# A change to a kernel

A Trainium2 kernel in raw Bass. Each change is traced through the code before it is run; then its result is given, and at the end why.

## The inputs

From the reference program:

~~~python
kernel_name = 'mk_flamingo_gated_d2_seqx_r4_4ac92a'
~~~

The reference program's inputs, by name, type and shape:

~~~text
x: float32 [8, 256, 256]
ctx_1024: float32 [8, 120, 256]
mask_Bx1xS2_bk0: bool [8, 1, 120]
mask_SxS2_fk0: float32 [256, 120]
mask_BxS2_bf0: bool [8, 120]
g_xattn: float32 [2]
g_ffn: float32 [2]
L0_xattn_Wq: float32 [256, 256]
L0_xattn_bq: float32 [256]
L0_xattn_Wk: float32 [256, 256]
L0_xattn_bk: float32 [256]
L0_xattn_Wv: float32 [256, 256]
L0_xattn_bv: float32 [256]
L0_xattn_Wo: float32 [256, 256]
L0_xattn_bo: float32 [256]
L0_ffn_Wq: float32 [16, 64, 256]
L0_ffn_Wk: float32 [16, 64, 256]
L0_ffn_Wv: float32 [8, 64, 256]
L0_ffn_Ws: float32 [16, 8, 256]
L0_ffn_Wd: float32 [16, 8, 256]
L0_ffn_Wo: float32 [8, 256, 64]
L1_xattn_W_q: float32 [256, 256]
L1_xattn_b_q: float32 [256]
L1_xattn_W_k: float32 [256, 256]
L1_xattn_b_k: float32 [256]
L1_xattn_W_v: float32 [256, 256]
L1_xattn_b_v: float32 [256]
L1_xattn_W_o: float32 [256, 256]
L1_xattn_b_o: float32 [256]
L1_ffn_Wg: float32 [256, 12]
L1_ffn_Wup: float32 [12, 256, 1024]
L1_ffn_bup: float32 [12, 1024]
L1_ffn_Wdown: float32 [12, 1024, 256]
L1_ffn_bdown: float32 [12, 256]
~~~

## The kernel

This version passes the check below. Parts that the changes do not touch are left out, as marked.

~~~python
from contextlib import ExitStack
import numpy as np
import concourse.bass as bass
from concourse import mybir
from concourse.alu_op_type import AluOpType as ALU
ACT = mybir.ActivationFunctionType
AX_X = mybir.AxisListType.X
F32 = mybir.dt.float32
F16 = mybir.dt.float16
BF16 = mybir.dt.bfloat16
I32 = mybir.dt.int32
U8 = mybir.dt.uint8
P = 128
# ... lines 14 to 21 left out
B, SQ, D = 8, 256, 256
# ... lines 23 to 28 left out
TILES = B * SQ // P
TPB = SQ // P
# ... lines 31 to 47 left out
    last = None
# ... lines 49 to 51 left out
        last = pe.matmul(out, lhs[1], rhs[0], start=False, stop=(n == len(terms) - 1))
# ... lines 53 to 76 left out
SETUP_BANKS = 4
STRAIGHT_AFTER = 11
def setup_stage(nc, a, s):
    with ExitStack() as ctx:
# ... lines 81 to 92 left out
        ps = ctx.enter_context(nc.psum_tensor("setup_psum", [P, SETUP_BANKS + 1, 512], F32))
# ... lines 94 to 130 left out
        def _(act):
# ... lines 132 to 140 left out
            for g, (_, dst, _) in enumerate(groups):
                act.wait_ge(transposed, g + 1)
                act.activation(flat(dst[0]), ps[:, g % SETUP_BANKS, :], ACT.Copy, scale=SPLIT).then_inc(hi_made, 1)
# ... lines 144 to 152 left out
        def _(pool):
# ... lines 154 to 174 left out
            pool.dma_start(s.bdown[:], a["L1_ffn_bdown"]).then_inc(small_loaded, 16)
            pool.dma_start(s.causal[:], a["mask_SxS2_fk0"].rearrange("(t p) k -> p t k", p=P)).then_inc(small_loaded, 16)
        @block.tensor
        def _(pe):
            pe.wait_ge(ident_made, 1)
            for g, (src, _, load) in enumerate(groups):
# ... lines 181 to 183 left out
                for j in range(4):
                    last = pe.transpose(ps[:, g % SETUP_BANKS, j * P:(j + 1) * P], src[j], s.ident[:])
                last.then_inc(transposed, 1)
            pe.wait_ge(small_loaded, 16 * SMALL_LOADS)
            pe.transpose(ps[:, SETUP_BANKS, 0:8], rows[:], s.ident[0:8, 0:8])
            pe.transpose(ps[:, SETUP_BANKS, 8:8 + E1 * 8], rowsu[:], s.ident[0:E1 * 8, 0:E1 * 8]).then_inc(transposed, 1)
        @block.vector
        def _(dve):
# ... lines 192 to 194 left out
            for g, (_, dst, _) in enumerate(groups):
# ... lines 196 to 200 left out
                dve.scalar_tensor_tensor(flat(dst[1]), ps[:, g % SETUP_BANKS, :], SPLIT, flat(dst[0]),
# ... lines 202 to 210 left out
            for w, scale in enumerate((1.0, DK ** -0.5)):
                dve.tensor_scalar(both(s.bqk[:])[:, :, w], both(ps[:, SETUP_BANKS, 0:8])[:, :, w], scale, None, ALU.mult)
            dve.tensor_reduce(s.odd_of[:], s.head_of[:].rearrange("p (j i) -> p i j", i=2), AX_X, ALU.add)
            dve.tensor_copy(s.bup[:], ps[:, SETUP_BANKS, 8:8 + E1 * 8].rearrange("p (e m) -> p e m", e=E1))
# ... lines 215 to 262 left out
def xattn_stage(nc, a, s, layer):
    t = f"x{layer}_"
    w = (s.w0, s.w1)[layer]
    with ExitStack() as ctx:
# ... lines 267 to 290 left out
        ps = ctx.enter_context(nc.psum_tensor(t + "ps", [P, 8, 512], F32))
        front, back = ps[:, 0, :], ps[:, 1, :]
        S = lambda u: ps[:, 2 + u % 2, 0:HG * SK].rearrange("p (h k) -> p h k", h=HG)
        PT = lambda u: ps[0:SK, 4 + u % 2, :].rearrange("p (h q) -> p h q", h=HG)
        O = lambda ti: ps[:, 6 + ti, 0:H * (DK + 1)].rearrange("p (h d) -> p h d", h=H)
# ... lines 296 to 512 left out
        def _(dve):
# ... lines 514 to 535 left out
            def evacuate(b, j):
                par = b % 2
                if j in XA_ACT:
                    dve.wait_ge(act_front, len(XA_ACT) * b + XA_ACT.index(j) + 1)
# ... lines 540 to 661 left out
def ffn_stage(nc, a, s):
# ... lines 663 to 668 left out
    with ExitStack() as ctx:
# ... lines 670 to 702 left out
        ps = ctx.enter_context(nc.psum_tensor(t + "ps", [P, 8, 512], F32))
        bank = lambda use: ps[:, USE[use] % 2, :]
        S = lambda h: ps[:, 2 + h % 2, :].rearrange("p (t k) -> p t k", t=TPB)
        PT = lambda h: ps[:, 4 + h % 2, :]
        O = lambda h: ps[:, 6 + (h // 2) % 2, 0:4 * VW].rearrange("p (h t d) -> p h t d", h=2, t=TPB)
# ... lines 708 to 1065 left out
        def _(dve):
# ... lines 1067 to 1148 left out
            def reciprocals(b, hp):
                h = 2 * hp
                dve.wait_ge(pv_done, H * b + h + 2)
                r = rs[hp % 2][:].rearrange("p (h t) -> p h t", h=2)
                dve.reciprocal(r, O(h)[:, :, :, DH]).then_inc(rs_done, 1)
            def back_lo(b, ti):
                use = b, (F_Z, ti)
                dve.wait_ge(act_high, HIGH[use] + 1)
                dve.tensor_tensor(zt[:, 1].rearrange("p c q -> p (c q)"), bank(use),
                                  zt[:, 0].rearrange("p c q -> p (c q)"), ALU.subtract).then_inc(z_done, 1)
            def update(b, ti):
                use, tile = (b, (F_OUT, ti)), TPB * b + ti
                dve.wait_ge(front_ready, USE[use] + 1)
                dve.scalar_tensor_tensor(s.x[:, tile, :], bank(use)[:, 0:D], s.tgu[:, 2:3], s.x[:, tile, :],
                                         ALU.mult, ALU.add).then_inc(out_done, 1)
                dve.wait_ge(out_done, tile + 1)
                tile_stats(dve, chain, s, tile)
            normalised_x(0)
            dve.wait_ge(made, 6)
            chain(dve.tensor_copy(rank16[:], s.rank[:, E1 - E0:E1]))
            for j in range(FF_FRONT - 1):
                if j == 0:
                    low_x(0)
                low(0, j)
                if j == 1:
                    dve.wait_ge(act_high, HIGH[0, (F_GATES, 0)] + 1)
                if j in GATE_STEPS:
                    gate_choice(GATE_STEPS.index(j))
                if j + 1 in VALUE_STEPS:
                    spread_values(0, VALUE_STEPS.index(j + 1))
            for b in range(B + 1):
                for h in range(H):
                    if b < B:
                        maxima(b, h)
                    if h == 0 and b < B - 1:
                        normalised_x(b + 1)
                    earlier(b, h, FF_LAG - 1, pt_part)
                    if h % 2 == 1:
                        if h >= 5 and b < B:
                            reciprocals(b, (h - 5) // 2)
                        elif h < 5 and b >= 1:
                            reciprocals(b - 1, (h - 5) // 2 + H // 2)
                    if h == 0 and b < B:
                        low(b, FF_FRONT - 1)
                    if h >= 1 and b < B - 1:
                        if h == 1:
                            low_x(b + 1)
                        low(b + 1, h - 1)
                    if b >= 1:
                        for ti in range(TPB):
                            if h == HEADS_STEPS[ti]:
                                heads_lo(b - 1, ti)
                            if h == MASK_STEPS[ti]:
                                spread_masks(b - 1, ti)
                            if h == SPLIT_STEPS[ti]:
                                back_lo(b - 1, ti)
                            if h == UPDATE_STEPS[ti]:
                                update(b - 1, ti)
                    if b < B - 1:
                        if h == GATE_STEPS[0]:
                            dve.wait_ge(act_high, HIGH[b + 1, (F_GATES, 0)] + 1)
                        if h in GATE_STEPS:
                            gate_choice(GATE_STEPS.index(h))
                        if h in VALUE_STEPS:
                            spread_values(b + 1, VALUE_STEPS.index(h))
            rsqrt_all(dve, Chain(dve, s.stage_step, RSQRT_LINKS, 1), s)
GATE_STEPS = [2, 3, 4, 5, 6]
VALUE_STEPS = [10, 11, 12, 13]
HEADS_STEPS = [4, 4]
MASK_STEPS = [7, 8]
M = HID // P
BT = TPB * P
NB = (TOP1 * TILES * P + E1 * (BT - 1)) // BT
CHOICES = TOP1 * TILES
UP_PAIRS = M // 2
LAST_TURN = (NB - 4) // 2
TOKENS = TILES * P
META = 1 + E1
WIDE = 272
RING = 6
# ... lines 1229 to 1234 stand in the diff
              "table_written", "out_based")
EXPERT_SEMS = ("up_hi", "up_split", "down_hi", "down_split", "turned", "xt_split", "u_ready",
               "h_gelu", "h_hi", "h_done", "y_ready", "y_done")
LOAD_SEMS = (*(f"{n}{i}" for n in ("u_loaded", "d_loaded", "y_added") for i in range(2)),
             *(f"x_loaded{i}" for i in range(RING)))
def run_blocks(eng, slot):
    for j in range(3):
        slot(j, j % 2, j // 2)
    with eng.Fori(1, LAST_TURN) as i:
        slot(2 * i + 1, 1, i)
        slot(2 * i + 2, 0, i + 1)
    for j in range(2 * LAST_TURN + 1, NB):
        slot(j, j % 2, j // 2)
def moe_stage(nc, a, s, out):
    t = "m_"
    rows_in = s.rows_in
    with ExitStack() as ctx:
        sb = lambda name, shape, dt=F32: ctx.enter_context(nc.sbuf_tensor(t + name, shape, dt))
        sems = {name: ctx.enter_context(nc.semaphore(t + name))
                for name in (*ROUTE_SEMS, *EXPERT_SEMS, *LOAD_SEMS)}
        sem = lambda name: sems[name]
        row_of = sb("row_of", [P, COLUMNS], I32)
        expert_of = sb("expert_of", [1, NB], I32)
        with ExitStack() as work:
            buf = lambda name, shape, dt=F32: work.enter_context(nc.sbuf_tensor(t + name, shape, dt))
            two = lambda name, shape, dt=F32: [buf(f"{name}{i}", shape, dt) for i in range(2)]
            uraw, draw = two("uraw", [P, C, HID]), two("draw", [P, M, D])
            us, dsp = two("us", [P, 2, C, HID], F16), two("ds", [P, 2, M, D], F16)
            xg = [buf(f"xg{i}", [P, TPB, WIDE]) for i in range(RING)]
            xt = two("xt", [P, 2, C, BT], F16)
            ps = work.enter_context(nc.psum_tensor(t + "ps", [P, 8, 512], F32))
            bue = two("bue", [P, M])
            weights = ExpertWeights(a, s, sem, uraw, draw, us, dsp, bue, expert_of)
            ident16 = buf("ident16", [P, P], F16)
            route(nc, s, t, sem, ps, xt, xg, rows_in, row_of, expert_of, weights, ident16, out)
            run_experts(nc, s, t, sem, work, ps, xg, xt, rows_in, row_of, ident16, out, weights)
def gather_rows(pool, j, sem, xg, rows_in, row_of):
    for ti in range(TPB):
        column = j * TPB + ti
        pool.indirect_dma_start(xg[j % RING][:, ti, :], None, rows_in[:, :],
                                bass.IndirectOffsetOnAxis(row_of[:, column:column + 1], 0)).then_inc(sem(f"x_loaded{j % RING}"), 16)
class ExpertWeights:
    def __init__(self, a, s, sem, uraw, draw, us, dsp, bue, expert_of):
        self.a, self.s, self.expert_of = a, s, expert_of
        self.uraw, self.draw, self.us, self.dsp, self.bue = uraw, draw, us, dsp, bue
        self.u_loaded = [sem(f"u_loaded{i}") for i in range(2)]
        self.d_loaded = [sem(f"d_loaded{i}") for i in range(2)]
        self.up_hi, self.up_split = sem("up_hi"), sem("up_split")
        self.down_hi, self.down_split = sem("down_hi"), sem("down_split")
        self.u_ready, self.y_ready = sem("u_ready"), sem("y_ready")
    def load_up(self, sp, j, par, turn=0, first=False):
        e = sp.value_load(self.expert_of[0:1, bass.ds(j, 1)], min_val=0, max_val=E1 - 1)
        if not first:
            sp.wait_ge(self.up_split, j + 1)
        sp.dma_start(self.uraw[par][:],
                     self.a["L1_ffn_Wup"][bass.ds(e, 1)].rearrange("o (c p) h -> (o p) c h", p=P)).then_inc(self.u_loaded[par], 16)
    def load_down(self, sp, j, par, turn=0, first=False):
        e = sp.value_load(self.expert_of[0:1, bass.ds(j, 1)], min_val=0, max_val=E1 - 1)
        if not first:
            sp.wait_ge(self.down_split, j + 1)
        sp.dma_start(self.draw[par][:],
                     self.a["L1_ffn_Wdown"][bass.ds(e, 1)].rearrange("o (m p) d -> (o p) m d", p=P)).then_inc(self.d_loaded[par], 16)
    def split_up_hi(self, act, j, par, turn, first=False):
        act.wait_ge(self.u_loaded[par], 16 * (turn + 1))
        if not first:
            act.wait_ge(self.u_ready, UP_PAIRS * (j + 1))
        act.activation(self.us[par][:, 0], self.uraw[par][:], ACT.Copy, scale=SPLIT).then_inc(self.up_hi, 1)
    def split_down_hi(self, act, j, par, turn, first=False):
        act.wait_ge(self.d_loaded[par], 16 * (turn + 1))
        if not first:
            act.wait_ge(self.y_ready, TPB * (j + 1))
        act.activation(self.dsp[par][:, 0], self.draw[par][:], ACT.Copy, scale=SPLIT).then_inc(self.down_hi, 1)
    def split_up_lo(self, dve, j, par, turn=0):
        e = dve.value_load(self.expert_of[0:1, bass.ds(j, 1)], min_val=0, max_val=E1 - 1)
        dve.tensor_copy(self.bue[par][:].unsqueeze(1), self.s.bup[:, bass.ds(e, 1), :])
        dve.wait_ge(self.up_hi, j + 1)
        dve.scalar_tensor_tensor(self.us[par][:, 1], self.uraw[par][:], SPLIT, self.us[par][:, 0],
                                 ALU.mult, ALU.subtract).then_inc(self.up_split, 1)
    def split_down_lo(self, dve, j, par, turn=0):
        dve.wait_ge(self.down_hi, j + 1)
        dve.scalar_tensor_tensor(self.dsp[par][:, 1], self.draw[par][:], SPLIT, self.dsp[par][:, 0],
                                 ALU.mult, ALU.subtract).then_inc(self.down_split, 1)
def route(nc, s, t, sem, ps, xt, xg, rows_in, row_of, expert_of, weights, ident16, out):
    xn_ready, xn_hi, xn_split = sem("xn_ready"), sem("xn_hi"), sem("xn_split")
    tr_ready, tr_done = sem("tr_ready"), sem("tr_done")
    gate_done = sem("gate_done")
    cw_exp, cwt_ready, cwt_done, b_ready, b_done = (
        sem("cw_exp"), sem("cwt_ready"), sem("cwt_done"), sem("b_ready"), sem("b_done"))
    dve_step = sem("dve_step")
    cw_ready, shifted = sem("cw_ready"), sem("shifted")
    masks_made = sem("masks_made")
    sel_ready = sem("sel_ready")
    counted = sem("counted")
    experts_ready = sem("experts_ready")
    hot_ready, map_ready, map_done = sem("hot_ready"), sem("map_ready"), sem("map_done")
    table_written, out_based = sem("table_written"), sem("out_based")
    with ExitStack() as prep:
        sb = lambda name, shape, dt=F32: prep.enter_context(nc.sbuf_tensor(t + name, shape, dt))
        two = lambda name, shape, dt=F32: [sb(f"{name}{i}", shape, dt) for i in range(2)]
        xn = sb("xn", [P, TILES, WIDE])
        limbs = xn[:].bitcast(F16)[:, :, 0:2 * D].rearrange("p t (l d) -> p t l d", l=2)
        xf = [xg[AHEAD + i][:, :, 0:D] for i in range(2)]
        token = sb("token", [P, TILES], I32)
        g, work, hit = (sb(n, [P, TILES, E1]) for n in ("g", "work", "hit"))
        chosen = sb("chosen", [P, TOP1, TILES, E1])
        picked = sb("picked", [P, TOP1, TILES, E1])
        sel, cw = sb("sel", [P, TILES, E1]), sb("cw", [P, TILES, E1])
        cw_out = xn[:, :, D + 1:D + META]
        sel16 = sb("sel16", [P, TILES, E1], F16)
        before, ones = sb("before", [P, P], F16), sb("ones", [P, P], F16)
        place = sb("place", [P, TILES, E1])
        top = sb("top", [P, 3, TILES])
        filled, blocks, sums = sb("filled", [P, E1], I32), sb("blocks", [P, E1]), two("sums", [P, SHIFT + E1])
        ends, start = sums[1][:, SHIFT:SHIFT + E1], sb("start", [P, E1])
        slot_f, slot_i = sb("slot_f", [P, CHOICES]), sb("slot_i", [P, CHOICES], I32)
        lane_i, column_i = sb("lane_i", [P, CHOICES], I32), sb("column_i", [P, CHOICES], I32)
        lane_2, column_2 = (sb(n, [P, CHOICES, 2], F16) for n in ("lane_2", "column_2"))
        lanes_i, lanes = sb("lanes_i", [P, P], I32), sb("lanes", [P, P], F16)
        row_i, row_2 = sb("row_i", [P, TILES], I32), sb("row_2", [P, TILES, 2], F16)
        lane_hot = sb("lane_hot", [P, CHOICES, P], F16)
        column_hot = weights.dsp[1][:].rearrange("p l m d -> p (l m d)")[:, 0:CHOICES * COLUMNS].rearrange(
            "p (n k) -> p n k", n=CHOICES)
        nth, nth_f = sb("nth", [1, NB], I32), sb("nth_f", [1, NB])
        past, expert_f = sb("past", [1, NB, E1]), sb("expert_f", [1, NB])
        cwt = sb("cwt", [E1, TILES * P])
        tr = lambda k: ps[:, k % 2, :].bitcast(F16)
        G = ps[:, 2, 0:TILES * E1].rearrange("p (t e) -> p t e", t=TILES)
        RANK = ps[:, 3, 0:TILES * E1].rearrange("p (t e) -> p t e", t=TILES)
# ... lines 1363 to 1369 stand in the diff
            chain = Chain(pool, masks_made)
            chain(pool.tensor_copy(ident16[:], s.ident[:]))
            pool.memset(ones[:], 1.0)
            chain(pool.memset(before[:], 1.0))
            chain(pool.iota(row_i[:], [[P, TILES]], base=1, channel_multiplier=1))
            chain(pool.iota(lanes_i[:], [[1, P]], base=0, channel_multiplier=0))
            pool.tensor_copy(row_2[:], bcast(row_i[:], 2))
            chain(pool.tensor_copy(lanes[:], lanes_i[:]))
            pool.iota(nth[:], [[1, NB]], base=0, channel_multiplier=0)
            pool.memset(xn[:, :, D + META:WIDE], 0.0)
            for i in range(2):
                pool.memset(sums[i][:, 0:SHIFT], 0.0)
            pool.iota(token[:], [[P, TILES]], base=0, channel_multiplier=1)
            pool.affine_select(out=before[:], in_=before[:], compare_op=ALU.is_ge, fill=0.0, base=-1,
                               pattern=[[1, P]], channel_multiplier=-1).then_inc(masks_made, 1)
            pool.wait_ge(table_written, 16)
            pool.wait_ge(map_done, 1)
            for j in range(AHEAD):
                gather_rows(pool, j, sem, xg, rows_in, row_of)
        @block.sync
        def _(sp):
            sp.wait_ge(cw_ready, 1)
            sp.dma_start(rows_in[1:1 + TOKENS, :].rearrange("(t p) d -> p t d", p=P), xn[:]).then_inc(table_written, 16)
            sp.wait_ge(experts_ready, 1)
            for j in range(2):
                weights.load_up(sp, j, j, first=True)
            for j in range(2):
                weights.load_down(sp, j, j, first=True)
            sp.wait_ge(b_done, B)
            sp.dma_start(out.rearrange("b (t p) d -> p (b t) d", p=P), s.x[:]).then_inc(out_based, 16)
        @block.scalar
        def _(act):
            def high_part(k):
                act.wait_ge(xn_ready, k + 1)
                act.activation(limbs[:, TPB * k:TPB * k + TPB, 0, :], xf[k % 2], ACT.Copy, scale=SPLIT).then_inc(xn_hi, 1)
            high_part(0)
            for k in range(B):
                if k + 1 < B:
                    high_part(k + 1)
                act.wait_ge(tr_ready, k + 1)
                if k >= 2:
                    act.wait_ge(gate_done, k - 1)
                act.activation(xt[k % 2][:].rearrange("p l c q -> p (l c q)"), tr(k), ACT.Copy).then_inc(tr_done, 1)
            act.wait_ge(shifted, 1)
            act.activation(work[:], work[:], ACT.Exp).then_inc(cw_exp, 1)
            for q in range(TILES // 4):
                act.wait_ge(cwt_ready, q + 1)
                act.activation(cwt[:, q * 512:(q + 1) * 512], CW_T(q), ACT.Copy).then_inc(cwt_done, 1)
            weights.split_up_hi(act, 0, 0, 0, first=True)
            weights.split_up_hi(act, 1, 1, 0, first=True)
            weights.split_down_hi(act, 0, 0, 0, first=True)
        @block.tensor
        def _(pe):
            def gate(k):
                pe.wait_ge(tr_done, k + 1)
                for ti in range(TPB):
                    last = matmul3(pe, G[:, TPB * k + ti, :],
# ... lines 1427 to 1432 stand in the diff
                if k >= 2:
                    pe.wait_ge(tr_done, k - 1)
                for hl in range(2):
                    for c in range(C):
                        for ti in range(TPB):
                            at = (hl * C + c) * SQ + ti * P
                            last = pe.transpose(tr(k)[:, at:at + P], limbs[:, TPB * k + ti, hl, c * P:(c + 1) * P], ident16[:])
                last.then_inc(tr_ready, 1)
                if k >= 1:
                    gate(k - 1)
            gate(B - 1)
            pe.wait_ge(masks_made, 6)
            pe.wait_ge(sel_ready, 1)
            pe.matmul(RANK, before[:], sel16[:], start=True, stop=False)
            for tile in range(TILES - 1):
                pe.matmul(RANK[:, tile + 1:, :], ones[:], bcast_mid(sel16[:, tile, :], TILES - 1 - tile),
                          start=False, stop=(tile == TILES - 2))
            for tile in range(TILES):
                last = pe.matmul(TOTAL, ones[:], sel16[:, tile, :], start=(tile == 0), stop=(tile == TILES - 1))
            last.then_inc(counted, 1)
            pe.wait_ge(cw_ready, 1)
            for q in range(TILES // 4):
                if q >= 2:
                    pe.wait_ge(cwt_done, q - 1)
# ... lines 1457 to 1476 stand in the diff
            dve.scalar_tensor_tensor(limbs[:, tiles, 1, :], xf[k % 2], SPLIT, limbs[:, tiles, 0, :],
                                     ALU.mult, ALU.subtract).then_inc(xn_split, 1)
        @block.vector
        def _(dve):
            chain = Chain(dve, dve_step)
            dve.sem_inc(weights.up_split, 2)
            dve.sem_inc(weights.down_split, 2)
            for k in range(B):
                if k >= 2:
                    dve.wait_ge(xn_split, k - 1)
                for ti in range(TPB):
                    tile = TPB * k + ti
                    ins = dve.tensor_scalar(xf[k % 2][:, ti, :], s.x[:, tile, :], s.mv[:, tile, 0:1],
                                            s.rstd[:, tile:tile + 1], ALU.subtract, ALU.mult)
                ins.then_inc(xn_ready, 1)
                if k >= 1:
                    lo_part(dve, k - 1)
            lo_part(dve, B - 1)
            dve.wait_ge(gate_done, B)
            chain(dve.tensor_scalar(g[:], G, UNSPLIT, None, ALU.mult))
            src = g[:]
            for r in range(TOP1):
                most = top[:, min(r, 1), :]
                chain(dve.tensor_reduce(most, src, AX_X, ALU.max))
                chain(dve.tensor_tensor(hit[:], src, bcast(most, E1), ALU.is_equal))
                chain(dve.tensor_tensor(hit[:], hit[:], bcast_mid(s.rank[:], TILES), ALU.mult))
                chain(dve.tensor_reduce(top[:, 2, :], hit[:], AX_X, ALU.max))
                chain(dve.tensor_tensor(chosen[:, r], hit[:], bcast(top[:, 2, :], E1), ALU.is_equal))
                if r < TOP1 - 1:
                    chain(dve.scalar_tensor_tensor(work[:], chosen[:, r], MASKED, src, ALU.mult, ALU.add))
                    src = work[:]
            chain(dve.tensor_tensor(sel[:], chosen[:, 0], chosen[:, 1], ALU.add))
            chain(dve.tensor_tensor(sel[:], sel[:], chosen[:, 2], ALU.add))
            dve.tensor_copy(sel16[:], sel[:]).then_inc(sel_ready, 1)
            dve.tensor_tensor(work[:], g[:], bcast(top[:, 0, :], E1), ALU.subtract).then_inc(shifted, 1)
            dve.wait_ge(masks_made, 6)
            dve.tensor_copy(nth_f[:], nth[:])
            dve.tensor_copy(xn[:, :, D].bitcast(I32), token[:])
            dve.wait_ge(cw_exp, 1)
            chain(dve.tensor_tensor(cw[:], work[:], sel[:], ALU.mult))
            chain(dve.tensor_reduce(top[:, 1, :], cw[:], AX_X, ALU.add))
            chain(dve.reciprocal(top[:, 2, :], top[:, 1, :]))
            chain(dve.tensor_scalar(top[:, 2, :], top[:, 2, :], s.tg[:, 3:4], None, ALU.mult))
            dve.tensor_tensor(cw_out, cw[:], bcast(top[:, 2, :], E1), ALU.mult).then_inc(cw_ready, 1)
            dve.wait_ge(counted, 1)
            chain(dve.tensor_scalar(filled[:], TOTAL, float(BT - 1), None, ALU.add))
            chain(dve.tensor_scalar(filled[:], filled[:], BT.bit_length() - 1, None, ALU.logical_shift_right))
            chain(dve.tensor_copy(blocks[:], filled[:]))
            chain(dve.tensor_copy(sums[1][:, SHIFT:], blocks[:]))
            for i, back in enumerate((1, 2, 4, 8)):
                chain(dve.tensor_tensor(sums[i % 2][:, SHIFT:], sums[1 - i % 2][:, SHIFT:],
                                        sums[1 - i % 2][:, SHIFT - back:SHIFT + E1 - back], ALU.add))
            chain(dve.tensor_tensor(start[:], ends, blocks[:], ALU.subtract))
            chain(dve.scalar_tensor_tensor(place[:], bcast_mid(start[:], TILES), float(BT), RANK, ALU.mult, ALU.add))
            chain(dve.tensor_tensor(picked[:].rearrange("p r t e -> p r (t e)"), chosen[:].rearrange("p r t e -> p r (t e)"),
                                    bcast_mid(place[:].rearrange("p t e -> p (t e)"), TOP1), ALU.mult))
            chain(dve.tensor_reduce(slot_f[:], picked[:].rearrange("p r t e -> p (r t) e"), AX_X, ALU.add))
            chain(dve.tensor_copy(slot_i[:], slot_f[:]))
            dve.tensor_scalar(lane_i[:], slot_i[:], P - 1, None, ALU.bitwise_and)
            chain(dve.tensor_scalar(column_i[:], slot_i[:], P.bit_length() - 1, None, ALU.logical_shift_right))
            dve.tensor_copy(lane_2[:], bcast(lane_i[:], 2))
            chain(dve.tensor_copy(column_2[:], bcast(column_i[:], 2)))
            chain(dve.tensor_tensor(past[:], bcast(nth_f[:], E1), bcast_mid(ends[0:1, :], NB), ALU.is_ge))
            chain(dve.tensor_reduce(expert_f[:], past[:], AX_X, ALU.add))
            dve.tensor_scalar(expert_of[:], expert_f[:], float(E1 - 1), None, ALU.min).then_inc(experts_ready, 1)
            spread = lambda ap, k: ap.unsqueeze(2).to_broadcast([P, TILES, k, 2])
            counting = lambda k: lanes[:, 0:2 * k].rearrange("p (k d) -> p k d", d=2).unsqueeze(1).to_broadcast([P, TILES, k, 2])
            for r in range(TOP1):
                group = slice(r * TILES, (r + 1) * TILES)
                into = column_hot[:, group, :].rearrange("p n (k d) -> p n k d", d=2)
                chain(dve.tensor_tensor(into, counting(COLUMNS // 2), spread(column_2[:, group, :], COLUMNS // 2), ALU.is_equal))
                dve.tensor_tensor(lane_hot[:, group, :].rearrange("p n (k d) -> p n k d", d=2),
                                  counting(P // 2), spread(lane_2[:, group, :], P // 2), ALU.is_equal)
                dve.tensor_tensor(into, into, spread(row_2[:], COLUMNS // 2), ALU.mult).then_inc(hot_ready, 1)
            dve.wait_ge(map_ready, 1)
            dve.tensor_copy(row_of[:], MAP).then_inc(map_done, 1)
            dve.wait_ge(experts_ready, 1)
            weights.split_up_lo(dve, 0, 0)
            for q in range(B):
                pair = slice(TPB * q, TPB * q + TPB)
                dve.wait_ge(b_ready, q + 1)
                dve.tensor_tensor(s.x[:, pair, :], s.x[:, pair, :], BASE(q), ALU.add).then_inc(b_done, 1)
def run_experts(nc, s, t, sem, ctx, ps, xg, xt, rows_in, row_of, ident16, out, weights):
# ... lines 1560 to 1576 left out
    U = lambda q: ps[:, q, :].rearrange("p (m k) -> p m k", m=2)
    T = ps[:, UP_PAIRS, :].bitcast(F16)
    Y = lambda ti: ps[:, UP_PAIRS + 1 + ti, 0:D]
# ... lines 1580 to 1712 left out
def build(nc, a, out):
    s = Store()
    with ExitStack() as ctx:
# ... lines 1716 to 1739 left out
        s.bdown = sb("bdown", [E1, D])
# ... lines 1741 to 1785 left out
~~~

## The check

Each version is built for the chip and then run in the instruction-level simulator with its race detector on. The run must end, and the outputs must be finite and agree with the reference within bounds. A version can fail by a data race, a semaphore race, a deadlock, NaN or inf, wrong values, a read of memory that it has not written, or a refusal by the build. The simulator fills memory that was never written with NaN and refuses most reads of bytes that still belong to an earlier tile. The race detector takes semaphore waits and drains, with what follows from them, as order. Queue order serves between TensorE's matmuls and transposes, except in the row-tile case below; on another engine it does not order a compute instruction's write after an earlier compute instruction's read, whatever the distance. It also counts as data races, when nothing orders them, two engines on one PSUM bank and 32-partition quadrant, reads included; two matmuls from different row tiles of one tiling mode into one bank and quadrant; and two Pool instructions in which different Q7 cores both read or both write the same 16 partitions, the cores being counted from each operand's start partition. A wait on an engine's compute instruction covers its earlier compute instructions. Most reads of SBUF or PSUM bytes last written under another tensor's name are refused, padding included.

## Change 1, to the kernel above

~~~diff
--- before.py
+++ after.py
@@ -1229,6 +1229,8 @@
 AHEAD = 3
 COLUMNS = NB * TPB
 SHIFT = 8
+BASE_BANKS = (0, 1, 2, 5, 3, 4, 0, 1)
+BASE_AHEAD = 4
 ROUTE_SEMS = ("xn_ready", "xn_hi", "xn_split", "tr_ready", "tr_done", "gate_done", "cw_exp", "cwt_ready",
               "cwt_done", "b_ready", "b_done", "dve_step", "cw_ready", "shifted", "masks_made",
               "sel_ready", "counted", "experts_ready", "hot_ready", "map_ready", "map_done",
@@ -1363,7 +1365,7 @@
         TOTAL = ps[:, 4, 0:E1]
         CW_T = lambda q: ps[0:E1, 5 + q % 2, :]
         MAP = ps[:, 7, 0:COLUMNS]
-        BASE = lambda q: ps[:, q % 4, :].rearrange("p (t d) -> p t d", t=TPB)
+        BASE = lambda q: ps[:, BASE_BANKS[q], :].rearrange("p (t d) -> p t d", t=TPB)
         block = prep.enter_context(nc.Block())
         @block.gpsimd
         def _(pool):
@@ -1427,6 +1429,14 @@
                                    [(tuple(xt[k % 2][:, hl, c, ti * P:(ti + 1) * P] for hl in range(2)),
                                      tuple(s.wg[:, hl, c, :] for hl in range(2))) for c in range(C)])
                 last.then_inc(gate_done, 1)
+            def base_part(q):
+                pe.wait_ge(cwt_done, 3 if q == 3 else q // 2 + 1)
+                if BASE_BANKS[q] in BASE_BANKS[:q]:
+                    pe.wait_ge(b_done, BASE_BANKS.index(BASE_BANKS[q]) + 1)
+                for ti in range(TPB):
+                    tile = TPB * q + ti
+                    last = pe.matmul(BASE(q)[:, ti, :], cwt[:, tile * P:(tile + 1) * P], s.bdown[:], start=True, stop=True)
+                last.then_inc(b_ready, 1)
             pe.wait_ge(masks_made, 1)
             for k in range(B):
                 pe.wait_ge(xn_split, k + 1)
@@ -1457,20 +1467,15 @@
                 for ti in range(4):
                     last = pe.transpose(CW_T(q)[:, ti * P:(ti + 1) * P], cw_out[:, 4 * q + ti, :], s.ident[:])
                 last.then_inc(cwt_ready, 1)
+            for q in range(BASE_AHEAD):
+                base_part(q)
             for n in range(CHOICES):
                 if n % TILES == 0:
                     pe.wait_ge(hot_ready, n // TILES + 1)
                 last = pe.matmul(MAP, lane_hot[:, n, :], column_hot[:, n, :], start=(n == 0), stop=(n == CHOICES - 1))
             last.then_inc(map_ready, 1)
-            for q in range(B):
-                if q % 2 == 0:
-                    pe.wait_ge(cwt_done, q // 2 + 1)
-                if q >= 4:
-                    pe.wait_ge(b_done, q - 3)
-                for ti in range(TPB):
-                    tile = TPB * q + ti
-                    last = pe.matmul(BASE(q)[:, ti, :], cwt[:, tile * P:(tile + 1) * P], s.bdown[:], start=True, stop=True)
-                last.then_inc(b_ready, 1)
+            for q in range(BASE_AHEAD, B):
+                base_part(q)
         def lo_part(dve, k):
             tiles = slice(TPB * k, TPB * k + TPB)
             dve.wait_ge(xn_hi, k + 1)
~~~

### Trace

1. The diff, hunk by hunk.
   - Hunk 1 adds `BASE_BANKS = (0, 1, 2, 5, 3, 4, 0, 1)` and `BASE_AHEAD = 4`.
   - Hunk 2 points `BASE(q)` at bank `BASE_BANKS[q]` instead of `q % 4`. Both the PE writes and the DVE reads use it.
   - Hunk 3 adds `base_part(q)`, with waits on `cwt_done` and sometimes `b_done`, two matmuls and one increment of `b_ready`.
   - Hunk 4 issues parts 0 to 3 before the MAP matmuls and parts 4 to 7 after them. It removes the old waits `cwt_done >= q//2+1` (even q only) and `b_done >= q-3` (q >= 4).

2. Other PSUM tenants of `route` are tr(k) in banks 0 and 1, G in 2, RANK in 3, TOTAL in 4, CW_T in 5 and 6, and MAP in 7. The new BASE banks are 0, 1, 2, 5, 3, 4, 0, 1, so bank 7 stays free of BASE. A bank holds 512 fp32, and `t=TPB` with 2 gives 256 per half, which equals D. The shape agrees with `s.x[:, pair, :]`.

3. Parts 0 and 1, banks 0 and 1. Is an ACT read of tr still open? The last readers are the ACT copies for k=6 (bank 0) and k=7 (bank 1), which raise `tr_done` to 7 and 8. PE ran `gate(7)`, which waits `tr_done >= 8`, before this point. Closed by `pe.wait_ge(tr_done, k + 1)`.

4. Part 2, bank 2. Does DVE still read G? The only printed read is `chain(dve.tensor_scalar(g[:], G, UNSPLIT, ...))`. It precedes the DVE copy that increments `sel_ready`, and PE waits `sel_ready >= 1` before RANK. A wait on an engine's compute instruction covers its earlier compute instructions, so the G read is over. PE's own G matmuls are also behind `gate_done`, which DVE awaited first.

5. Part 3, bank 5. CW_T(0) and CW_T(2) lie in bank 5, CW_T(1) and CW_T(3) in bank 6. ACT reads CW_T(2) in the copy that raises `cwt_done` to 3. The plain formula for q=3 would give only 2, which would leave that read open. The code has `3 if q == 3 else q // 2 + 1`, so PE waits for 3. ACT may then be reading CW_T(3), but that is bank 6. The bank is clear of both engines.

6. Data of `cwt`. Copy group g covers columns 512g to 512g+511, that is tiles 4g to 4g+3.
   - q=0: tiles 0, 1, group 0, wait 1.
   - q=1: tiles 2, 3, wait 1.
   - q=2: tiles 4, 5, group 1, wait 2.
   - q=3: tiles 6, 7, group 1, wait 3.
   - q=4, 5: tiles 8 to 11, group 2, wait 3.
   - q=6, 7: tiles 12 to 15, group 3, wait 4.

   Every read follows its writer. `s.bdown` is loaded in the setup stage, where PE waits the full `small_loaded` count; its name is unchanged and its first use merely moves within this same stage.

7. Bank conflict during the early parts. At that time DVE may be reading TOTAL (bank 4) for `filled` and RANK (bank 3) for `place`. The early writes touch 0, 1, 2 and 5 only. The Trainium skill's PSUM page puts the hazard at the same bank and 32-partition quadrant, so different banks are safe. ACT has only CW_T left: at q=0 after `cwt_done` 1 it may read banks 6 and 5, while PE writes banks 0, 1, 2; bank 5 awaits 3.

8. Parts 4 and 5, banks 3 and 4. Could DVE still be reading RANK or TOTAL? PE has by then passed `hot_ready >= 3` at n=32 of the MAP loop (n // 16 + 1 = 3). The `hot_ready` increments sit on DVE instructions after both `filled` and `place`. This is the order that the move of the loop could have lost, and it is the reason these two parts stay after MAP. Closed.

9. Parts 6 and 7 reuse banks 0 and 1. q=6: `BASE_BANKS[:6]` contains 0, index 0, so PE waits `b_done >= 1`, which DVE raises on reading BASE(0). q=7: `BASE_BANKS[:7]` contains 1, index 1, wait `b_done >= 2`, raised on BASE(1). For q=0 to 5 the bank is not among the earlier ones, so no wait is needed. While PE writes bank 0, DVE may read part 1 to 5 in banks 1, 2, 5, 3 or 4, never bank 0.

10. Counts. PE raises `b_ready` once per part in order 0 to 7, and DVE waits q+1 before reading BASE(q), by the same table. Each semaphore has one incrementing engine (`cwt_done` ACT, `b_done` DVE, `b_ready` PE). SP's `b_done >= 8` is still met. No increment is ambiguous.

11. Deadlock. Before MAP, PE now waits for `cwt_done` up to 3. All four `cwt_ready` increments come before that in PE's stream, and ACT's copies need only `shifted` and `cwt_ready`. DVE reaches `shifted` and `cw_ready` without MAP. After MAP, `b_done` 1 needs DVE past `map_ready` (already issued), `experts_ready` and `up_hi`. That in turn needs ACT and SP's weight loads, which do not wait for parts 6 or 7. No cycle.

12. Accumulation bits. Each BASE matmul has start and stop True and its own half-bank, so clearing the bits of the first half costs nothing: no later matmul adds there. The early parts fall between closed groups, since RANK and TOTAL ended before and MAP has not begun. Row tiles: the BASE operands start at partition 0, as do the transposes into bank 5, and the ACT read with `cwt_done` 3 separates the two anyway.

13. After the stage, `run_experts` writes U from bank 0 on, and T and Y above. Its block is left out. It is entered after the Block of `route` and its SBUF buffers close, and BASE reads already sat in U's bank 0 before the exit. The new last reads are banks 0 and 1, and banks 3, 4 and 5 are read earlier by the same DVE stream. `last` inside `base_part` is local and does not disturb the MAP loop's `last`.

14. Weighing. No fault was found on the printed lines. The riskiest new access is part 3 in bank 5 against ACT's read of CW_T(2), closed by `3 if q == 3`. Next is the reuse at q=6, 7, closed by the `b_done` index wait. The forecast is that the version passes.

Verdict before the run: it passes the check (chance of passing: 95 in 100).

### Result

The version passed the check. It also gave the right result on a Trainium2 chip.

## Why change 1 passed

A near version failed with a data race:

~~~text
PsumBankConflict: PSUM bank conflict (core 0): PE WRITE(m_ps) and the earlier DVE READ(m_ps) both use PSUM bank 3, partitions 0-31, and nothing orders them: the earlier instruction is DVE instruction #1585 and engine PE is only synchronized with DVE instructions through #1575.
[cut]
~~~

From that version to this one:

~~~diff
--- before.py
+++ after.py
@@ -1230,5 +1230,6 @@
 COLUMNS = NB * TPB
 SHIFT = 8
-BASE_BANKS = 6
+BASE_BANKS = (0, 1, 2, 5, 3, 4, 0, 1)
+BASE_AHEAD = 4
 ROUTE_SEMS = ("xn_ready", "xn_hi", "xn_split", "tr_ready", "tr_done", "gate_done", "cw_exp", "cwt_ready",
               "cwt_done", "b_ready", "b_done", "dve_step", "cw_ready", "shifted", "masks_made",
@@ -1365,5 +1366,5 @@
         CW_T = lambda q: ps[0:E1, 5 + q % 2, :]
         MAP = ps[:, 7, 0:COLUMNS]
-        BASE = lambda q: ps[:, q % BASE_BANKS, :].rearrange("p (t d) -> p t d", t=TPB)
+        BASE = lambda q: ps[:, BASE_BANKS[q], :].rearrange("p (t d) -> p t d", t=TPB)
         block = prep.enter_context(nc.Block())
         @block.gpsimd
@@ -1430,8 +1431,7 @@
                 last.then_inc(gate_done, 1)
             def base_part(q):
-                if q % 2 == 0:
-                    pe.wait_ge(cwt_done, q // 2 + 1)
-                if q >= BASE_BANKS:
-                    pe.wait_ge(b_done, q - BASE_BANKS + 1)
+                pe.wait_ge(cwt_done, 3 if q == 3 else q // 2 + 1)
+                if BASE_BANKS[q] in BASE_BANKS[:q]:
+                    pe.wait_ge(b_done, BASE_BANKS.index(BASE_BANKS[q]) + 1)
                 for ti in range(TPB):
                     tile = TPB * q + ti
@@ -1468,5 +1468,5 @@
                     last = pe.transpose(CW_T(q)[:, ti * P:(ti + 1) * P], cw_out[:, 4 * q + ti, :], s.ident[:])
                 last.then_inc(cwt_ready, 1)
-            for q in range(BASE_BANKS):
+            for q in range(BASE_AHEAD):
                 base_part(q)
             for n in range(CHOICES):
@@ -1475,5 +1475,5 @@
                 last = pe.matmul(MAP, lane_hot[:, n, :], column_hot[:, n, :], start=(n == 0), stop=(n == CHOICES - 1))
             last.then_inc(map_ready, 1)
-            for q in range(BASE_BANKS, B):
+            for q in range(BASE_AHEAD, B):
                 base_part(q)
         def lo_part(dve, k):
~~~

The change moves half of the BASE matmuls ahead of the MAP matmuls, while DVE may still be reading RANK (bank 3) and TOTAL (bank 4). `BASE_BANKS = (0, 1, 2, 5, 3, 4, 0, 1)` with `BASE_AHEAD = 4` keeps the early parts in banks 0, 1, 2 and 5. Banks 3 and 4 wait until PE has passed `pe.wait_ge(hot_ready, n // TILES + 1)`. DVE's `hot_ready` increments come after its reads for `filled` and `place`, and a wait covers earlier instructions of that engine.

The near version used `q % BASE_BANKS` with 6 and issued `range(BASE_BANKS)` before MAP, so part 3 wrote bank 3 with no wait for the `place` read. The message names exactly PE WRITE against DVE READ in bank 3. It does not name the source lines. The likely read is `place`, the tenth compute instruction after the one that raises `cw_ready`, which fits #1585 against #1575.

Putting part 3 in bank 5 brings its own hazard, ACT's read of CW_T(2); `3 if q == 3` closes it, and removing that is not run. The deciding rule, that two engines on one bank and quadrant must be ordered, comes from the message and the Trainium skill's PSUM page.

The trace in hindsight. The forecast was right. Step 8 decided it: it asked whether DVE could still be reading RANK or TOTAL, and closed that with `hot_ready` reaching 3 at n=32, naming the order that the near version lost. Step 5 closed bank 5 with `cwt_done` 3, and step 9 the reuse of banks 0 and 1. The banks, tile groups and semaphore counts recount as stated. Step 13 touched the left-out block of `run_experts`, and the entry of that stage stays unprinted. The pass and the correct chip result settle that doubt for this version.

To carry over. When PE writes to reused PSUM banks are moved earlier, list each bank's last reader on another engine and find the wait, already passed at the new place, that covers that read. A wait further down the old order no longer protects it.
